# A software-pipelined attention, post-norm and channel-mix block over sixteen batches, with hand-placed semaphores on five engines

A Trainium2 kernel in raw Bass, reviewed for correctness before it was run.

## The reference

~~~python
import numpy as np
import jax
import jax.numpy as jnp
def _softmax(x, axis=-1):
    return jax.nn.softmax(x, axis=axis)
def _gelu(x):
    return jax.nn.gelu(x, approximate=True)
def _silu(x):
    return jax.nn.silu(x)
def _sigmoid(x):
    return jax.nn.sigmoid(x)
def _layernorm(x, axis=-1, eps=1e-05):
    m = jnp.mean(x, axis=axis, keepdims=True)
    v = jnp.var(x, axis=axis, keepdims=True)
    return (x - m) / jnp.sqrt(v + eps)
def _scatter_add(tgt, idx, src, axis=0):
    return tgt.at[idx].add(src)
def _segment_sum(src, seg, n):
    return jax.ops.segment_sum(src, seg, n)
kernel_name = 'mk_seq_postln_d1_jaxref_r8_549e9b'
def setup_inputs(seed: int=0):
    np.random.seed(seed)
    _w = jnp.asarray
    def _L0_attn_setup():
        import jax, jax.numpy as jnp
        import numpy as np
        HEAD_NUM = 16
        NEG_BIG = 1000000.0
        key = jax.random.key(seed)
        ks = jax.random.split(key, 5)
        E = 128
        B, S = (1, 512)
        x = jax.random.normal(ks[0], (B, S, E), dtype=jnp.float32)
        W1 = jax.random.normal(ks[1], (E, 3 * E), dtype=jnp.float32) * (1.0 / np.sqrt(E))
        b1 = jax.random.normal(ks[2], (3 * E,), dtype=jnp.float32) * 0.02
        Wp = jax.random.normal(ks[3], (E, E), dtype=jnp.float32) * (1.0 / np.sqrt(E))
        bp = jax.random.normal(ks[4], (E,), dtype=jnp.float32) * 0.02
        return {'x': x, 'W1': W1, 'b1': b1, 'Wp': Wp, 'bp': bp}
    _L0_attn_in = _L0_attn_setup()
    def _L0_ffn_setup():
        import jax, jax.numpy as jnp
        import numpy as np
        DIM = 128
        def _reference_tuple_inner(x, W_r, W_k, W_v, mu_r, mu_k):
            B, T, C = x.shape
            x_prev = jnp.concatenate([jnp.zeros((B, 1, C), x.dtype), x[:, :-1, :]], axis=1)
            xr = mu_r * x + (1.0 - mu_r) * x_prev
            xk = mu_k * x + (1.0 - mu_k) * x_prev
            r = jax.nn.sigmoid(jnp.einsum('btc,dc->btd', xr, W_r))
            k = jnp.einsum('btc,dc->btd', xk, W_k)
            k_act = jnp.square(jax.nn.relu(k))
            out = r * jnp.einsum('btc,dc->btd', k_act, W_v)
            new_state = x[:, -1, :]
            return (out, new_state)
        key = jax.random.key(seed)
        ks = jax.random.split(key, 6)
        B, T, C = (8, 256, DIM)
        x = jax.random.normal(ks[0], (B, T, C), dtype=jnp.float32)
        s = 1.0 / np.sqrt(C)
        W_r = jax.random.uniform(ks[1], (C, C), jnp.float32, -s, s)
        W_k = jax.random.uniform(ks[2], (C, C), jnp.float32, -s, s)
        W_v = jax.random.uniform(ks[3], (C, C), jnp.float32, -s, s)
        mu_r = jax.random.uniform(ks[4], (C,), jnp.float32)
        mu_k = jax.random.uniform(ks[5], (C,), jnp.float32)
        return {'x': x, 'W_r': W_r, 'W_k': W_k, 'W_v': W_v, 'mu_r': mu_r, 'mu_k': mu_k}
    _L0_ffn_in = _L0_ffn_setup()
    _d = {'L0_attn_x': _L0_attn_in['x'], 'L0_attn_W1': _L0_attn_in['W1'], 'L0_attn_b1': _L0_attn_in['b1'], 'L0_attn_Wp': _L0_attn_in['Wp'], 'L0_attn_bp': _L0_attn_in['bp'], 'L0_ffn_W_r': _L0_ffn_in['W_r'], 'L0_ffn_W_k': _L0_ffn_in['W_k'], 'L0_ffn_W_v': _L0_ffn_in['W_v'], 'L0_ffn_mu_r': _L0_ffn_in['mu_r'], 'L0_ffn_mu_k': _L0_ffn_in['mu_k']}
    _x0 = _d['L0_attn_x']
    _d['L0_attn_x'] = jax.random.normal(jax.random.fold_in(jax.random.key(seed), 1), (16, 512, 128), dtype=_x0.dtype)
    del _x0
    return _d
def reference(L0_attn_x, L0_attn_W1, L0_attn_b1, L0_attn_Wp, L0_attn_bp, L0_ffn_W_r, L0_ffn_W_k, L0_ffn_W_v, L0_ffn_mu_r, L0_ffn_mu_k):
    def _L0_attn_ref(x, W1, b1, Wp, bp):
        import jax, jax.numpy as jnp
        import numpy as np
        HEAD_NUM = 16
        NEG_BIG = 1000000.0
        B, S, E = x.shape
        H = HEAD_NUM
        d = E // H
        dk = jnp.asarray(d, x.dtype) ** 0.5
        h = x @ W1 + b1
        h = jnp.swapaxes(h.reshape(B, S, H, 3 * d), 1, 2)
        q, k, v = (h[..., :d], h[..., d:2 * d], h[..., 2 * d:])
        w = jnp.einsum('bhqd,bhkd->bhqk', q, k) / dk
        mask = jnp.tril(jnp.ones((S, S), dtype=x.dtype))
        w = jax.nn.softmax(w * mask - (1.0 - mask) * NEG_BIG, axis=-1)
        a = jnp.einsum('bhqk,bhkd->bhqd', w, v)
        a = jnp.swapaxes(a, 1, 2).reshape(B, S, E)
        return a @ Wp + bp
    def _L0_ffn_ref(x, W_r, W_k, W_v, mu_r, mu_k):
        import jax, jax.numpy as jnp
        import numpy as np
        DIM = 128
        def _reference_tuple_inner(x, W_r, W_k, W_v, mu_r, mu_k):
            B, T, C = x.shape
            x_prev = jnp.concatenate([jnp.zeros((B, 1, C), x.dtype), x[:, :-1, :]], axis=1)
            xr = mu_r * x + (1.0 - mu_r) * x_prev
            xk = mu_k * x + (1.0 - mu_k) * x_prev
            r = jax.nn.sigmoid(jnp.einsum('btc,dc->btd', xr, W_r))
            k = jnp.einsum('btc,dc->btd', xk, W_k)
            k_act = jnp.square(jax.nn.relu(k))
            out = r * jnp.einsum('btc,dc->btd', k_act, W_v)
            new_state = x[:, -1, :]
            return (out, new_state)
        return _reference_tuple_inner(x, W_r, W_k, W_v, mu_r, mu_k)[0]
    x = L0_attn_x
    x = _layernorm(x + _L0_attn_ref(x, L0_attn_W1, L0_attn_b1, L0_attn_Wp, L0_attn_bp), axis=-1)
    x = _layernorm(x + _L0_ffn_ref(x, L0_ffn_W_r, L0_ffn_W_k, L0_ffn_W_v, L0_ffn_mu_r, L0_ffn_mu_k), axis=-1)
    return x
_drawn_inputs = setup_inputs
def setup_inputs(seed=0):
    import zlib
    import numpy as np
    out = dict(_drawn_inputs(seed))
    spreads = {}
    factors = {'L0_attn_b1': 3.065, 'L0_attn_bp': 2.784, 'L0_ffn_W_r': 3.182, 'L0_ffn_mu_r': 6.298}
    for name, (base, spread) in spreads.items():
        noise = np.random.default_rng([zlib.crc32(name.encode()), seed]).standard_normal(out[name].shape)
        drawn = base * np.exp(spread * noise) if base else spread * noise
        out[name] = jnp.asarray(drawn.astype(out[name].dtype))
    for name, factor in factors.items():
        out[name] = (out[name] * factor).astype(out[name].dtype)
    return out
~~~

## The kernel

A first version; none has passed the check yet.

The kernel computes the whole layer (causal attention, projection, LayerNorm, gated channel mix, LayerNorm) as a six-stage pipeline, X, A, S, T, D and E, in which each step works on up to six neighbouring batches. Scores are formed from three-way bf16 splits of q and k. A cheap first pass finds the row maxima, and they are folded into the second pass as two extra contraction rows. One PSUM bank, `spare`, is shared by thirteen small uses in a fixed order. The steady steps run in a `Fori` loop, and the same step function is unrolled for the fill and the drain.

~~~python
from contextlib import ExitStack
import concourse.bass as bass
from concourse import mybir
F32 = mybir.dt.float32
BF16 = mybir.dt.bfloat16
ACT = mybir.ActivationFunctionType
ALU = mybir.AluOpType
AX_X = mybir.AxisListType.X
P = 128
BATCH, SEQ, E = 16, 512, 128
HEADS, DH = 16, 8
PAIRS = HEADS // 2
BLK = 64
NBLK = SEQ // BLK
TT = SEQ // P
CHUNKS = NBLK // 2 + 1
GROUPS = 2 * CHUNKS
QUARTET = 4
TERMS = 6 * DH
MROWS = 2
LEADING = 3 * DH
PARTS = 3
EPS = 1e-5
MASKED = -1e30
SCALE = DH ** -0.5
C_IDENT, C_SUMS, C_DUP, C_MASK, C_END = 0, 128, 256, 384, 448
OFFSET = {"X": 3, "A": 2, "S": 1, "T": 0, "D": -1, "E": -2}
FIRST_STEP, LOOP_FROM, LOOP_TO, LAST_STEP = -3, 2, 12, 17
SPARE_USES = {
    (0, 0): ("T", "max1"), (0, 1): ("A", "xT"),
    (1, 0): ("A", "q"), (1, 1): ("A", "k"),
    (2, 0): ("E", "key"), (2, 1): ("D", "sums0"),
    (3, 0): ("E", "gate"), (3, 1): ("D", "sums1"),
    (4, 0): ("E", "value"), (4, 1): ("A", "v"),
    (5, 0): ("S", "max0"),
    (6, 0): ("D", "project"),
    (8, 0): ("D", "hT"),
}
def is_static(b):
    return isinstance(b, int)
def active(stage, b):
    return not is_static(b) or 0 <= b + OFFSET[stage] < BATCH
def before(stage, b):
    n = b + OFFSET[stage]
    return min(max(n, 0), BATCH) if is_static(b) else n
def spare_before(b, name=None):
    n = 0
    for stage in ("A", "S", "T", "D", "E"):
        uses = sum(s == stage for s, _ in SPARE_USES.values())
        n = n + uses * before(stage, b)
    for _, (stage, use) in sorted(SPARE_USES.items()):
        if use == name:
            break
        if name is not None and active(stage, b):
            n = n + 1
    return n
def max_chunk(c):
    if c == 0 or c == CHUNKS - 1:
        return [(NBLK - 1 - c, 0, BLK * (NBLK - c))]
    return [(NBLK - 1 - c, 0, BLK * (NBLK - c)), (c - 1, BLK * (NBLK - c), BLK * c)]
def exp_chunk(c):
    if c == 0 or c == CHUNKS - 1:
        return [(c, 0, SEQ - BLK * c)]
    return [(c, 0, SEQ - BLK * c), (NBLK - c, SEQ - BLK * c, BLK * c)]
def block_program(nc, x, W1, b1, Wp, bp, Wr, Wk, Wv, mu_r, mu_k, consts, out):
    with ExitStack() as ctx:
        def sb(name, shape, dt=F32):
            return ctx.enter_context(nc.sbuf_tensor(name, shape, dt))
        def ps(name, shape):
            return ctx.enter_context(nc.psum_tensor(name, shape, F32))
        def sem(name):
            return ctx.enter_context(nc.semaphore(name))
        cst = sb("cst", [P, C_END])
        ident = cst[:, C_IDENT:C_IDENT + P]
        sums_sel = cst[:, C_SUMS:C_SUMS + P]
        dup = sb("dup", [BLK, P], BF16)
        qmask = sb("qmask", [BLK, BLK], BF16)
        w1 = sb("w1", [E, 3 * E])
        w1p = sb("w1p", [E, 3, E])
        wff = sb("wff", [E, 3, E])
        wffT = sb("wffT", [E, 3, E])
        wpp = sb("wpp", [P, 2, E])
        rows = sb("rows", [1, 4 * E])
        rowsp = sb("rowsp", [1, 3, E])
        ones = sb("ones", [1, P])
        bias = sb("bias", [P, 3 * E])
        mus = sb("mus", [P, 2])
        half_power = sb("half_power", [P, TT])
        xa = sb("xa", [P, 2, TT, E])
        xT = sb("xT", [P, SEQ])
        qk = sb("qk", [P, 2, SEQ])
        qk_rest = sb("qk_rest", [P, 2, SEQ])
        qk_parts = sb("qk_parts", [P, 2 * PARTS, SEQ], BF16)
        vnat = sb("vnat", [P, TT, 2, DH * PAIRS])
        qop = sb("qop", [P, 2, PAIRS, SEQ], BF16)
        kop = sb("kop", [P, 2, PAIRS, SEQ], BF16)
        vop = sb("vop", [P, 2, NBLK, 4, DH, PAIRS])
        rowmax = sb("rowmax", [P, 2, PAIRS, NBLK])
        negmax = sb("negmax", [QUARTET * NBLK, P])
        negmax_parts = sb("negmax_parts", [QUARTET * NBLK, MROWS, P], BF16)
        probs = sb("probs", [P, 2, QUARTET, SEQ])
        osum = sb("osum", [P, 2, SEQ])
        inv = sb("inv", [P, 2, SEQ])
        attn = sb("attn", [P, 2, SEQ])
        xres = sb("xres", [P, TT, E])
        xbias = sb("xbias", [P, TT, E])
        y = sb("y", [P, TT, E])
        stats = sb("stats", [P, 2, TT, 6])
        moments = sb("moments", [P, 2, TT, 2])
        vareps = sb("vareps", [P, 2, TT])
        rstd = sb("rstd", [P, 2, TT])
        h = sb("h", [P, 2, TT, E])
        hT = sb("hT", [P, SEQ + 1])
        step_d = sb("step_d", [P, SEQ])
        scaled = sb("scaled", [P, 2, SEQ])
        mixed = sb("mixed", [P, 2, SEQ])
        krelu = sb("krelu", [P, SEQ])
        ksq = sb("ksq", [P, SEQ])
        egate = sb("egate", [P, SEQ])
        egate1 = sb("egate1", [P, SEQ])
        gate = sb("gate", [P, SEQ])
        gated = sb("gated", [P, SEQ])
        z = sb("z", [P, TT, E])
        result = sb("result", [P, TT, E])
        tps = ps("tps", [P, 2, SEQ])
        sps = ps("sps", [P, 2, 2, SEQ])
        ops = ps("ops", [P, SEQ])
        spare = ps("spare", [P, SEQ])
        d_parts = nc.dram_tensor("d_parts", (2, 2, 2, PAIRS, DH, PARTS, SEQ), BF16, kind="Internal").ap()
        d_max = nc.dram_tensor("d_max", (2, MROWS, 2, QUARTET * NBLK, BLK), BF16, kind="Internal").ap()
        weights_in = sem("weights_in")
        wpp_cleared = sem("wpp_cleared")
        kop_cleared = sem("kop_cleared")
        vop_cleared = sem("vop_cleared")
        setup_pe = sem("setup_pe")
        setup_act = sem("setup_act")
        setup_dve = sem("setup_dve")
        armed = sem("armed")
        xa_in = sem("xa_in")
        xres_in = sem("xres_in")
        spare_written = sem("spare_written")
        spare_read = sem("spare_read")
        qk_split = sem("qk_split")
        split_step = sem("split_step")
        qk_copied = sem("qk_copied")
        parts_out = sem("parts_out")
        ops_in = [sem("ops_in0"), sem("ops_in1")]
        vop_in = sem("vop_in")
        s_done = sem("s_done")
        s_reduced = sem("s_reduced")
        max_copied = sem("max_copied")
        max_high = sem("max_high")
        max_split = sem("max_split")
        max_out = sem("max_out")
        max_in = [sem("max_in0"), sem("max_in1")]
        t_done = sem("t_done")
        exp_done = sem("exp_done")
        masked = sem("masked")
        pv_done = sem("pv_done")
        o_copied = sem("o_copied")
        inv_done = sem("inv_done")
        attn_done = sem("attn_done")
        xbias_done = sem("xbias_done")
        stats_done = sem("stats_done")
        moments_done = sem("moments_done")
        vareps_done = sem("vareps_done")
        rstd_done = sem("rstd_done")
        h_done = sem("h_done")
        hT_copied = sem("hT_copied")
        step_done = sem("step_done")
        scaled_done = sem("scaled_done")
        mixed_done = sem("mixed_done")
        krelu_done = sem("krelu_done")
        ksq_done = sem("ksq_done")
        egate_done = sem("egate_done")
        egate1_done = sem("egate1_done")
        gate_done = sem("gate_done")
        z_done = sem("z_done")
        stats2_done = sem("stats2_done")
        moments2_done = sem("moments2_done")
        vareps2_done = sem("vareps2_done")
        rstd2_done = sem("rstd2_done")
        result_done = sem("result_done")
        stored = sem("stored")
        def wait(eng, semaphore, value, alone=True):
            if is_static(value):
                if value > 0:
                    eng.wait_ge(semaphore, value)
            else:
                eng.wait_ge(semaphore, value)
                if alone:
                    eng.wait_ge(armed, 1)
        def run_steps(eng, step):
            for b in range(FIRST_STEP, LOOP_FROM):
                step(b, b % 2)
            with eng.Fori(LOOP_FROM, LOOP_TO, 2) as b:
                step(b, LOOP_FROM % 2)
                step(b + 1, (LOOP_FROM + 1) % 2)
            for b in range(LOOP_TO, LAST_STEP + 1):
                step(b, b % 2)
        block = ctx.enter_context(nc.Block())
        @block.sync
        def _(sp):
            for dst, src in (
                (cst[:], consts),
                (w1[:], W1),
                (wff[:, 0, :], Wr), (wff[:, 1, :], Wk), (wff[:, 2, :], Wv),
                (rows[:, 0:3 * E], b1.rearrange("(o n) -> o n", o=1)),
                (rows[:, 3 * E:], bp.rearrange("(o n) -> o n", o=1)),
                (mus[:, 0:1], mu_r.rearrange("(n o) -> n o", o=1)),
                (mus[:, 1:2], mu_k.rearrange("(n o) -> n o", o=1)),
            ):
                sp.dma_start(dst, src).then_inc(weights_in, 16)
            sp.wait_ge(wpp_cleared, 1)
            for half in range(2):
                for t in range(QUARTET):
                    r = (half * QUARTET + t) * 2 * DH
                    sp.dma_start(wpp[32 * t:32 * t + 2 * DH, half, :], Wp[r:r + 2 * DH, :]).then_inc(weights_in, 16)
            def load_operands(n, batch, par, half):
                prs = slice(QUARTET * half, QUARTET * half + QUARTET)
                for hh in range(2):
                    r = BLK * hh
                    for qk_i, operand, order in ((0, qop, (0, 0, 1)), (1, kop, (2, 1, 2))):
                        src = d_parts[par, qk_i, hh, prs]
                        for i, part in enumerate(order):
                            sp.dma_start(operand[r + DH * i:r + DH * i + DH, par, prs, :],
                                         src[:, :, part, :].rearrange("p d n -> d p n")).then_inc(ops_in[half], 16)
                        sp.dma_start(operand[r + LEADING:r + TERMS, par, prs, :],
                                     src.rearrange("p d t n -> (d t) p n")).then_inc(ops_in[half], 16)
            def load_max(b, stage, par, half, count):
                wait(sp, max_split, count + 1)
                sp.dma_start(d_max[half].rearrange("i h r q -> r i h q"),
                             negmax_parts[:].rearrange("r i (h q) -> r i h q", h=2)).then_inc(max_out, 16)
                wait(sp, max_out, 16 * (count + 1))
                for hh in range(2):
                    r = BLK * hh + TERMS
                    sp.dma_start(qop[r:r + MROWS, par, QUARTET * half:QUARTET * half + QUARTET, :],
                                 d_max[half, :, hh].rearrange("i r q -> i (r q)")).then_inc(max_in[half], 16)
            def step(b, par):
                other = 1 - par
                if active("S", b):
                    wait(sp, pv_done, GROUPS * before("T", b))
                    wait(sp, spare_read, spare_before(b))
                    wait(sp, vop_in, 64 * before("S", b))
                    for half in range(2):
                        for hh in range(2):
                            sp.dma_start(
                                vop[BLK * hh:BLK * hh + BLK, other, :, hh].rearrange(
                                    "k (t two) d p -> k two t (d p)", two=2)[:, half],
                                vnat[BLK * half:BLK * half + BLK, :, hh, :]).then_inc(vop_in, 16)
                if active("S", b):
                    wait(sp, parts_out, 16 * before("A", b))
                    wait(sp, t_done, 4 * GROUPS * before("T", b))
                    load_operands(b, None, other, 1)
                if active("T", b):
                    load_max(b, "T", par, 1, 2 * before("T", b) + 1)
                if active("X", b):
                    wait(sp, spare_written, spare_before(b))
                    wait(sp, xa_in, 16 * before("X", b))
                    sp.dma_start(xa[:, other], x[b + OFFSET["X"]].rearrange("(t p) e -> p t e", p=P)).then_inc(xa_in, 16)
                if active("D", b):
                    wait(sp, xbias_done, before("D", b))
                    sp.dma_start(xres[:], x[b + OFFSET["D"]].rearrange("(t p) e -> p t e", p=P)).then_inc(xres_in, 16)
                if active("A", b):
                    wait(sp, qk_split, before("A", b) + 1)
                    wait(sp, ops_in[0], 256 * before("A", b))
                    wait(sp, ops_in[1], 256 * before("S", b))
                    sp.dma_start(d_parts[par].rearrange("k h p d t n -> (h p d) k t n"),
                                 qk_parts[:].rearrange("r (k t) n -> r k t n", k=2)).then_inc(parts_out, 16)
                if active("S", b):
                    load_max(b, "S", other, 0, 2 * before("S", b))
                if active("A", b):
                    wait(sp, parts_out, 16 * (before("A", b) + 1))
                    if active("T", b):
                        wait(sp, t_done, 4 * GROUPS * before("T", b) + 4 * CHUNKS)
                    load_operands(b, None, par, 0)
                if active("E", b):
                    wait(sp, result_done, before("E", b) + 1)
                    sp.dma_start(out[b + OFFSET["E"]].rearrange("(t p) e -> p t e", p=P), result[:]).then_inc(stored, 16)
            sp.wait_ge(kop_cleared, 1)
            sp.wait_ge(vop_cleared, 2)
            run_steps(sp, step)
            sp.wait_ge(stored, 16 * BATCH)
        @block.tensor
        def _(pe):
            pe.wait_ge(weights_in, 16 * 17)
            for i in range(3):
                last = nc.tensor.transpose(spare[:, E * i:E * i + E], wff[:, i, :], ident)
            last.then_inc(setup_pe, 1)
            pe.wait_ge(setup_act, 1)
            pe.wait_ge(setup_dve, 1)
            for i in range(2):
                nc.tensor.matmul(spare[:, i:i + 1], rowsp[:, i, :], ones[:, 0:1], start=True, stop=True)
            nc.tensor.matmul(spare[:, E:2 * E], ones[:], rowsp[:, 2, :], start=True, stop=True)
            nc.tensor.matmul(spare[:, 2 * E:3 * E], ones[:], rows[:, 3 * E:], start=True, stop=True).then_inc(setup_pe, 1)
            pe.wait_ge(setup_act, 2)
            pe.wait_ge(armed, 1)
            def rowmax_transpose(par, half):
                src = rowmax[:, par, QUARTET * half:QUARTET * half + QUARTET, :].rearrange("p a b -> p (a b)")
                return nc.tensor.transpose(spare[0:QUARTET * NBLK, 0:P], src, ident)
            def tokens_by_weights(tokensT, weights):
                for t in range(TT):
                    last = nc.tensor.matmul(spare[:, P * t:P * t + P], tokensT[:, P * t:P * t + P], weights,
                                            start=True, stop=True)
                return last
            def spare_use(b, par, g, place):
                stage, use = SPARE_USES.get((g, place), (None, None))
                if stage is None or not active(stage, b):
                    return
                wait(pe, spare_read, spare_before(b, use))
                if use == "xT":
                    wait(pe, xa_in, 16 * (before("A", b) + 1))
                    for t in range(TT):
                        last = nc.tensor.transpose(spare[:, P * t:P * t + P], xa[:, par, t, :], ident)
                elif use in ("q", "k"):
                    last = nc.tensor.matmul(spare[:], w1p[:, "qk".index(use), :], xT[:], start=True, stop=True)
                elif use == "v":
                    last = tokens_by_weights(xT, w1p[:, 2, :])
                elif use == "max0":
                    wait(pe, s_reduced, 2 * GROUPS * before("S", b) + GROUPS)
                    last = rowmax_transpose(1 - par, 0)
                elif use == "max1":
                    wait(pe, s_reduced, 2 * GROUPS * (before("T", b) + 1))
                    last = rowmax_transpose(par, 1)
                elif use in ("sums0", "sums1"):
                    half = int(use[-1])
                    wait(pe, o_copied, 2 * before("D", b) + half + 1)
                    last = nc.tensor.matmul(spare[:], sums_sel, osum[:, half, :], start=True, stop=True)
                elif use == "project":
                    wait(pe, attn_done, 2 * (before("D", b) + 1))
                    for t in range(TT):
                        for half in range(2):
                            last = nc.tensor.matmul(spare[:, P * t:P * t + P], attn[:, half, P * t:P * t + P],
                                                    wpp[:, half, :], start=half == 0, stop=half == 1)
                elif use == "hT":
                    wait(pe, h_done, before("D", b) + 1)
                    for t in range(TT):
                        last = nc.tensor.transpose(spare[:, P * t:P * t + P], h[:, 1 - par, t, :], ident)
                elif use == "key":
                    wait(pe, mixed_done, 2 * (before("E", b) + 1))
                    last = nc.tensor.matmul(spare[:], wffT[:, 1, :], mixed[:, 1, :], start=True, stop=True)
                elif use == "gate":
                    last = tokens_by_weights(mixed[:, 0], wffT[:, 0, :])
                elif use == "value":
                    wait(pe, ksq_done, before("E", b) + 1)
                    last = tokens_by_weights(ksq, wffT[:, 2, :])
                last.then_inc(spare_written, 1)
            def t_chunk(b, par, g, i):
                n = 4 * GROUPS * before("T", b) + 4 * g + i
                half, c = divmod(g, CHUNKS)
                if c == 0 and i == 0:
                    wait(pe, max_in[half], 32 * (before("T", b) + 1))
                wait(pe, exp_done, n - 1)
                pair = QUARTET * half + i
                for a, off, w in exp_chunk(c):
                    for hh in range(2):
                        r = slice(BLK * hh, BLK * hh + TERMS + MROWS)
                        last = nc.tensor.matmul(tps[BLK * hh:BLK * hh + BLK, i % 2, off:off + w],
                                                kop[r, par, pair, BLK * a:BLK * a + BLK],
                                                qop[r, par, pair, BLK * a:SEQ], start=True, stop=True)
                last.then_inc(t_done, 1)
            def s_chunk(b, par, g, i):
                n = 2 * GROUPS * before("S", b) + 2 * g + i
                half, c = divmod(g, CHUNKS)
                if c == 0 and i == 0:
                    wait(pe, ops_in[half], 256 * (before("S", b) + 1))
                wait(pe, s_reduced, n - 1)
                for k in range(2):
                    pair = QUARTET * half + 2 * i + k
                    blocks = max_chunk(c)
                    for j, (a, off, w) in enumerate(blocks):
                        for hh in range(2):
                            r = slice(BLK * hh, BLK * hh + LEADING)
                            nc.tensor.matmul(sps[BLK * hh:BLK * hh + BLK, i, k, off:off + w],
                                             qop[r, par, pair, BLK * a:BLK * a + BLK],
                                             kop[r, par, pair, 0:w], start=j == 0, stop=False,
                                             skip_group_check=True)
                    for j, (a, off, w) in enumerate(blocks):
                        last = nc.tensor.matmul(sps[:, i, k, off + w - BLK:off + w], dup[:], qmask[:],
                                                start=False, stop=j == len(blocks) - 1, skip_group_check=True)
                last.then_inc(s_done, 1)
            def pv(entries, par, g):
                half, c = divmod(g, CHUNKS)
                if c == 0:
                    wait(pe, o_copied, 2 * entries + half)
                    if half == 0:
                        wait(pe, vop_in, 64 * (entries + 1))
                wait(pe, masked, GROUPS * entries + g + 1)
                blocks = exp_chunk(c)
                for a, off, w in blocks:
                    for t in range(QUARTET):
                        last = nc.tensor.matmul(ops[32 * t:32 * t + 32, BLK * a:SEQ],
                                                vop[:, par, a, :, :, QUARTET * half + t].rearrange("k s d -> k (s d)"),
                                                probs[:, g % 2, t, off:off + w],
                                                start=c == 0, stop=c == CHUNKS - 1, skip_group_check=True)
                last.then_inc(pv_done, 1)
            def step(b, par):
                for g in range(GROUPS):
                    if active("T", b):
                        t_chunk(b, par, g, 0)
                        t_chunk(b, par, g, 1)
                    spare_use(b, par, g, 0)
                    if active("S", b):
                        s_chunk(b, 1 - par, g, 0)
                    if active("T", b):
                        t_chunk(b, par, g, 2)
                        t_chunk(b, par, g, 3)
                    if active("S", b):
                        s_chunk(b, 1 - par, g, 1)
                    if g == 0 and active("D", b):
                        pv(before("D", b), 1 - par, GROUPS - 1)
                    elif g > 0 and active("T", b):
                        pv(before("T", b), par, g - 1)
                    spare_use(b, par, g, 1)
            run_steps(pe, step)
        @block.scalar
        def _(act):
            act.wait_ge(setup_pe, 1)
            nc.scalar.copy(wffT[:].rearrange("p a b -> p (a b)"), spare[:, 0:3 * E]).then_inc(setup_act, 1)
            act.wait_ge(setup_pe, 2)
            nc.scalar.copy(bias[:, 0:2], spare[:, 0:2])
            nc.scalar.copy(bias[:, E:3 * E], spare[:, E:3 * E]).then_inc(setup_act, 1)
            act.wait_ge(setup_act, 2)
            act.wait_ge(armed, 1)
            def spare_use(b, par, g, place):
                stage, use = SPARE_USES.get((g, place), (None, None))
                if stage is None or not active(stage, b) or use in ("v", "sums0", "sums1", "project", "value"):
                    return
                n = before(stage, b)
                if use in ("max0", "max1"):
                    m = 2 * n + (0 if use == "max0" else 1)
                    wait(act, max_split, m)
                wait(act, spare_written, spare_before(b, use) + 1)
                if use == "xT":
                    ins = nc.scalar.copy(xT[:], spare[:])
                elif use in ("q", "k"):
                    i = "qk".index(use)
                    wait(act, qk_split, n)
                    ins = nc.scalar.activation(qk[:, i, :], spare[:], ACT.Identity, bias=bias[:, i:i + 1])
                elif use in ("max0", "max1"):
                    ins = nc.scalar.activation(negmax[:], spare[0:QUARTET * NBLK, 0:P], ACT.Copy, scale=-1.0)
                elif use == "hT":
                    wait(act, mixed_done, 2 * n)
                    ins = nc.scalar.copy(hT[:, 1:SEQ + 1], spare[:])
                elif use == "key":
                    wait(act, ksq_done, n)
                    ins = nc.scalar.activation(krelu[:], spare[:], ACT.Relu)
                elif use == "gate":
                    wait(act, egate1_done, n)
                    ins = nc.scalar.activation(egate[:], spare[:], ACT.Exp, scale=-1.0)
                ins.then_inc(spare_read, 1)
            def exp_chunk_of(b, g, i):
                n = before("T", b)
                half, c = divmod(g, CHUNKS)
                if i == 0:
                    wait(act, pv_done, GROUPS * n + g - 1)
                wait(act, t_done, 4 * GROUPS * n + 4 * g + i + 1)
                w = SEQ if c < CHUNKS - 1 else SEQ // 2
                nc.scalar.activation(probs[:, g % 2, i, 0:w], tps[:, i % 2, 0:w], ACT.Exp, scale=SCALE)\
                    .then_inc(exp_done, 1)
            def copy_o(n, half):
                wait(act, attn_done, 2 * n + half - 1)
                wait(act, pv_done, GROUPS * n + CHUNKS * (half + 1))
                nc.scalar.copy(osum[:, half, :], ops[:]).then_inc(o_copied, 1)
            def step(b, par):
                for g in range(GROUPS):
                    if active("T", b):
                        exp_chunk_of(b, g, 0)
                        exp_chunk_of(b, g, 1)
                    spare_use(b, par, g, 0)
                    if active("T", b):
                        exp_chunk_of(b, g, 2)
                        exp_chunk_of(b, g, 3)
                    if g == 0 and active("D", b):
                        copy_o(before("D", b), 1)
                    if g == CHUNKS and active("T", b):
                        copy_o(before("T", b), 0)
                    spare_use(b, par, g, 1)
            run_steps(act, step)
        @block.vector
        def _(dve):
            nc.vector.memset(wpp[:], 0.0).then_inc(wpp_cleared, 1)
            nc.vector.memset(ones[:], 1.0)
            nc.vector.memset(kop[:], 1.0).then_inc(kop_cleared, 1)
            nc.vector.memset(hT[:, 0:1], 0.0)
            dve.wait_ge(weights_in, 16 * 17)
            nc.vector.tensor_copy(dup[:], cst[0:BLK, C_DUP:C_DUP + P])
            nc.vector.tensor_copy(qmask[:], cst[0:BLK, C_MASK:C_MASK + BLK])
            for i in range(3):
                order = "c (h p d) -> c h p d" if i < 2 else "c (h d p) -> c h p d"
                nc.vector.tensor_copy(
                    w1p[:, i, :].rearrange(order, h=2, d=DH),
                    w1[:].rearrange("c (p h i d) -> c i h p d", h=2, i=3, d=DH)[:, i])
                last = nc.vector.tensor_copy(
                    rowsp[:, i, :].rearrange(order, h=2, d=DH),
                    rows[:, 0:3 * E].rearrange("c (p h i d) -> c i h p d", h=2, i=3, d=DH)[:, i])
            last.then_inc(setup_dve, 1)
            dve.wait_ge(setup_dve, 1)
            dve.wait_ge(setup_act, 2)
            nc.vector.memset(half_power[:], -0.5).then_inc(armed, 1)
            def reduce_chunk(b, par, g, i):
                n = 2 * GROUPS * before("S", b) + 2 * g + i
                half, c = divmod(g, CHUNKS)
                wait(dve, s_done, n + 1, alone=False)
                pairs = slice(QUARTET * half + 2 * i, QUARTET * half + 2 * i + 2)
                for a, off, w in max_chunk(c):
                    last = nc.vector.reduce_max(rowmax[:, par, pairs, a], sps[:, i, :, off:off + w], axis=AX_X)
                last.then_inc(s_reduced, 1)
            def layer_norm_moments(src, i, n, ready, value, done_stats, done_moments):
                wait(dve, ready, value)
                for t in range(TT):
                    last = nc.vector.bn_stats(out=stats[:, i, t, :], in_=src[:, t, :])
                last.then_inc(done_stats, 1)
                wait(dve, done_stats, n + 1)
                for t in range(TT):
                    last = nc.vector.bn_aggr(out=moments[:, i, t, :], in_=stats[:, i, t, :])
                last.then_inc(done_moments, 1)
            def spare_use(b, par, g, place):
                stage, use = SPARE_USES.get((g, place), (None, None))
                if stage is None or not active(stage, b):
                    return
                n = before(stage, b)
                written = spare_before(b, use) + 1
                if use == "v":
                    wait(dve, vop_in, 64 * before("S", b) + (64 if active("S", b) else 0))
                    wait(dve, spare_written, written)
                    nc.vector.tensor_tensor(
                        vnat[:].rearrange("p t h r -> p t (h r)"), spare[:].rearrange("p (t r) -> p t r", t=TT),
                        bias[:, E:2 * E].unsqueeze(1).to_broadcast([P, TT, E]), ALU.add).then_inc(spare_read, 1)
                elif use in ("sums0", "sums1"):
                    half = int(use[-1])
                    wait(dve, spare_written, written)
                    nc.vector.reciprocal(inv[:, half, :], spare[:]).then_inc(spare_read, 1)
                elif use == "project":
                    wait(dve, xbias_done, n + 1)
                    wait(dve, h_done, n)
                    wait(dve, spare_written, written)
                    nc.vector.tensor_tensor(y[:].rearrange("p t e -> p (t e)"), spare[:],
                                            xbias[:].rearrange("p t e -> p (t e)"), ALU.add).then_inc(spare_read, 1)
                elif use == "value":
                    wait(dve, gate_done, n + 1)
                    wait(dve, z_done, n)
                    wait(dve, spare_written, written)
                    nc.vector.tensor_tensor(gated[:], spare[:], gate[:], ALU.mult).then_inc(spare_read, 1)
            def divide(b, half):
                n = before("D", b)
                wait(dve, spare_read, spare_before(b, f"sums{half}") + 1)
                nc.vector.tensor_tensor(attn[:, half, :], osum[:, half, :], inv[:, half, :], ALU.mult)\
                    .then_inc(attn_done, 1)
            def step(b, par):
                for g in range(GROUPS):
                    if active("S", b):
                        reduce_chunk(b, 1 - par, g, 0)
                    if g in (3, 4) and active("D", b):
                        divide(b, g - 3)
                    if g == 6 and active("E", b):
                        layer_norm_moments(z, 1, before("E", b), z_done, before("E", b) + 1, stats2_done, moments2_done)
                    if g == 7 and active("D", b):
                        layer_norm_moments(y, 0, before("D", b), spare_read, spare_before(b, "project") + 1,
                                           stats_done, moments_done)
                    if g == 4 and active("E", b):
                        n = before("E", b)
                        wait(dve, z_done, n)
                        wait(dve, egate1_done, n + 1)
                        nc.vector.reciprocal(gate[:], egate1[:]).then_inc(gate_done, 1)
                    spare_use(b, par, g, 0)
                    if active("S", b):
                        reduce_chunk(b, 1 - par, g, 1)
                    spare_use(b, par, g, 1)
            run_steps(dve, step)
        @block.gpsimd
        def _(pool):
            nc.gpsimd.memset(vop[:], 0.0).then_inc(vop_cleared, 1)
            pool.wait_ge(vop_cleared, 1)
            for par in range(2):
                for hh in range(2):
                    last = nc.gpsimd.memset(vop[BLK * hh:BLK * hh + BLK, par, :, 2 + hh], 1.0)
            last.then_inc(vop_cleared, 1)
            pool.wait_ge(armed, 1)
            def mask_group(b, g):
                n = before("T", b)
                wait(pool, exp_done, 4 * GROUPS * n + 4 * g + 4)
                for _, off, _ in exp_chunk(g % CHUNKS):
                    for hh in range(2):
                        v = probs[BLK * hh:BLK * hh + BLK, g % 2, :, off:off + BLK]
                        last = nc.gpsimd.affine_select(out=v, in_=v, compare_op=ALU.is_ge, fill=0.0, base=0,
                                                       pattern=[[0, QUARTET], [1, BLK]], channel_multiplier=-1)
                last.then_inc(masked, 1)
            def split_qk(b, i):
                n = before("A", b)
                part = lambda t: qk_parts[:, t:2 * PARTS - t:2 * PARTS - 1 - 2 * t, :]
                if i == 0:
                    wait(pool, spare_read, spare_before(b, "k") + 1)
                    wait(pool, parts_out, 16 * n)
                    nc.gpsimd.tensor_copy(part(0), qk[:]).then_inc(split_step, 1)
                    return
                wait(pool, split_step, 3 * n + i)
                if i == 1:
                    nc.gpsimd.tensor_tensor(qk_rest[:], qk[:], part(0), ALU.subtract).then_inc(split_step, 1)
                elif i == 2:
                    nc.gpsimd.tensor_copy(part(1), qk_rest[:]).then_inc(split_step, 1)
                else:
                    nc.gpsimd.tensor_tensor(part(2), qk_rest[:], part(1), ALU.subtract).then_inc(qk_split, 1)
            def split_max(n, b, use):
                wait(pool, spare_read, spare_before(b, use) + 1)
                wait(pool, max_out, 16 * n)
                nc.gpsimd.tensor_copy(negmax_parts[:, 0, :], negmax[:]).then_inc(max_high, 1)
                wait(pool, max_high, n + 1)
                nc.gpsimd.tensor_tensor(negmax_parts[:, 1, :], negmax[:], negmax_parts[:, 0, :], ALU.subtract)\
                    .then_inc(max_split, 1)
            def normalise(i, n, src, dst, done_moments, done_eps, done_rstd, done):
                wait(pool, done_moments, n + 1)
                nc.gpsimd.tensor_scalar(vareps[:, i, :], moments[:, i, :, 1], EPS, None, ALU.add).then_inc(done_eps, 1)
                wait(pool, done_eps, n + 1)
                nc.gpsimd.tensor_tensor(rstd[:, i, :], vareps[:, i, :], half_power[:], ALU.pow).then_inc(done_rstd, 1)
                wait(pool, done_rstd, n + 1)
                for t in range(TT):
                    last = nc.gpsimd.tensor_scalar(dst[:, t, :], src[:, t, :], moments[:, i, t, 0:1],
                                                   rstd[:, i, t:t + 1], ALU.subtract, ALU.mult)
                last.then_inc(done, 1)
            def mix(b):
                n = before("D", b)
                wait(pool, spare_read, spare_before(b, "hT") + 1)
                nc.gpsimd.tensor_tensor(step_d[:], hT[:, 1:SEQ + 1], hT[:, 0:SEQ], ALU.subtract).then_inc(step_done, 1)
                wait(pool, step_done, n + 1)
                for i in range(2):
                    nc.gpsimd.tensor_scalar(scaled[:, i, :], step_d[:], mus[:, i:i + 1], None, ALU.mult)\
                        .then_inc(scaled_done, 1)
                for i in range(2):
                    wait(pool, scaled_done, 2 * n + i + 1)
                    nc.gpsimd.tensor_tensor(mixed[:, i, :], scaled[:, i, :], hT[:, 0:SEQ], ALU.add)\
                        .then_inc(mixed_done, 1)
            def step(b, par):
                for g in range(GROUPS):
                    if active("T", b):
                        mask_group(b, g)
                    if g == 0 and active("T", b):
                        split_max(2 * before("T", b) + 1, b, "max1")
                    if g == 2 and active("E", b):
                        n = before("E", b)
                        wait(pool, spare_read, spare_before(b, "key") + 1)
                        nc.gpsimd.tensor_tensor(ksq[:], krelu[:], krelu[:], ALU.mult).then_inc(ksq_done, 1)
                    if g == 3 and active("E", b):
                        n = before("E", b)
                        wait(pool, spare_read, spare_before(b, "gate") + 1)
                        nc.gpsimd.tensor_scalar(egate1[:], egate[:], 1.0, None, ALU.add).then_inc(egate1_done, 1)
                    if g in (2, 3, 4, 5) and active("A", b):
                        split_qk(b, g - 2)
                    if g == 4 and active("E", b):
                        n = before("E", b)
                        wait(pool, spare_read, spare_before(b, "value") + 1)
                        nc.gpsimd.tensor_tensor(z[:].rearrange("p t e -> p (t e)"), gated[:],
                                                h[:, par].rearrange("p t e -> p (t e)"), ALU.add).then_inc(z_done, 1)
                    if g == 5 and active("S", b):
                        split_max(2 * before("S", b), b, "max0")
                    if g == 5 and active("D", b):
                        n = before("D", b)
                        wait(pool, xres_in, 16 * (n + 1))
                        wait(pool, h_done, n)
                        nc.gpsimd.tensor_tensor(xbias[:], xres[:],
                                                bias[:, 2 * E:3 * E].unsqueeze(1).to_broadcast([P, TT, E]),
                                                ALU.add).then_inc(xbias_done, 1)
                    if g == 6 and active("E", b):
                        n = before("E", b)
                        wait(pool, stored, 16 * n)
                        normalise(1, n, z, result, moments2_done, vareps2_done, rstd2_done, result_done)
                    if g == 7 and active("D", b):
                        normalise(0, before("D", b), y, h[:, 1 - par], moments_done, vareps_done, rstd_done, h_done)
                    if g == 8 and active("D", b):
                        mix(b)
            run_steps(pool, step)
def shape_constants(np):
    c = np.zeros((P, C_END), np.float32)
    c[:, C_IDENT:C_IDENT + P] = np.eye(P)
    for r in range(P):
        c[r + 2 * DH if r % 32 < 2 * DH else r, C_SUMS + r] = 1.0
    c[0:BLK, C_DUP:C_DUP + P] = np.tile(np.eye(BLK), (1, 2))
    c[0:BLK, C_MASK:C_MASK + BLK] = np.triu(np.full((BLK, BLK), MASKED), 1)
    return c
INPUTS = ["L0_attn_x", "L0_attn_W1", "L0_attn_b1", "L0_attn_Wp", "L0_attn_bp",
          "L0_ffn_W_r", "L0_ffn_W_k", "L0_ffn_W_v", "L0_ffn_mu_r", "L0_ffn_mu_k"]
def kernel(**inputs):
    import numpy as np
    import concourse.bacc as bacc
    from concourse.bass_utils import run_bass_kernel_spmd
    nc = bacc.Bacc("TRN2", target_bir_lowering=False, num_devices=1)
    arrays = {name: np.ascontiguousarray(inputs[name]) for name in INPUTS}
    arrays["shape_constants"] = shape_constants(np)
    args = [nc.dram_tensor(name, a.shape, mybir.dt.from_np(a.dtype), kind="ExternalInput").ap()
            for name, a in arrays.items()]
    args.append(nc.dram_tensor("out", (BATCH, SEQ, E), F32, kind="ExternalOutput").ap())
    block_program(nc, *args)
    return run_bass_kernel_spmd(nc, [arrays], core_ids=[0]).results[0]["out"]
~~~

## The check

The check is the build for the chip, then a run in the instruction-level simulator with its race detector on. The run must end, and the outputs must be finite and agree with the reference within bounds. The ways it can end:

A. it passes
B. a data race: two accesses to the same memory (SBUF, PSUM or DRAM) that nothing orders, a PSUM bank conflict among them
C. a semaphore race: a wait that different increments can meet, or an increment or clear that is not ordered with a wait and can change what the wait sees
D. deadlock or hang: instructions wait on each other for ever, whether the build finds the cycle, the simulator stops, or the run times out
E. NaN or inf turns up in an output or on the way
F. wrong values: finite, but they differ from the reference by more than the check allows
G. a read of memory that was never written or still holds another tile's data, or an access out of bounds
H. the build refuses the kernel: no space, an operand or instruction that the hardware rules do not allow, or a check of the builder such as low-precision accumulation
I. the chip stops the program with an error

## The review, before the run

**Space.** The eight PSUM banks are all used: `tps` 2, `sps` 4, `ops` 1, `spare` 1. SBUF comes to about 155 KiB per partition, which fits.

**Layouts.**
- The slices in `part` give q parts at 0, 1, 2 and k parts at 5, 4, 3. The orders `(0, 0, 1)` and `(2, 1, 2)` plus the `(d t)` rows therefore give the six intended products.
- `exp_chunk` covers key blocks 0; 1, 7; 2, 6; 3, 5; 4. `max_chunk` covers the query blocks with matching widths.
- `sums_sel`, the rows of `wpp` and the column orders of `w1p` agree with heads numbered 2·pair + h.

**PSUM accumulation.** In `sps` only `j == 0` starts, once per pair of quadrants. The second block lands on clear bits, and the mask matmul adds where bits are set. In `ops`, chunk 0 spans all 512 columns with one start per quadrant. Both are safe.

**Reuse of buffers.**
- `tps`: `exp_done >= n - 1` covers index n-2.
- `sps`: `s_reduced >= n - 1` covers index n-2.
- `probs`: `GROUPS * n + g - 1` covers group g-2.
- `ops`: `o_copied` guards each half.
- `osum`: `attn_done` at `2 * n + half - 1` is exact.
- `vnat` and `vop`: `vop_in` and `pv_done` cover them.
- `spare` is strictly serial through `spare_written` and `spare_read`, although ACT and DVE both increment the latter.
- `hT`, `mixed`, `y`, `z`, `gate` and `result` each have a wait or a chain through the next consumer.

**Deadlock.** Following SP, PE, ACT, DVE and Pool through a full step finds each wait served by work earlier in the step or in the previous step. The hT path (project, moments, normalise, transpose, mix) closes without a cycle.

**Numerics.** The max split into two bf16 parts cancels between numerator and sum. Gate logits have a spread near 8, so `Exp` stays finite. The row sums are positive.

**DMA semaphores.** The Trainium skill, in "DMA: Bandwidth & Descriptors", says that DMAs in flight together on one semaphore can fill each other's counts. Most streams here are serialised before the next issue:
- `xa_in`, `vop_in`, `max_out`, `parts_out` and `ops_in[0]` have an SP wait.
- `max_in`, `xres_in` and `stored` are ordered through their consumer.

`ops_in[1]` is the exception. `load_operands(b, None, other, 1)` issues 16 DMAs, worth 256. Before it stand `wait(sp, parts_out, 16 * before("A", b))` and `wait(sp, t_done, 4 * GROUPS * before("T", b))`. From step 1 on, `t_done` shows that PE finished the previous step's T chunks. PE had therefore passed the earlier `wait(pe, ops_in[half], ...)` for half 1.

At b = 0, `before("T", 0)` is 0, so both the `t_done` and the `pv_done` waits vanish. The remaining SP waits are:
- `spare_read >= 9`, whose ninth read is `max0` at (5, 0) of step -1. PE issues that before its half-1 S chunk.
- `vop_in >= 64`.
- `parts_out >= 32`.
- From step -1, `max_split >= 1`, which needs only half 0.

None of these shows that PE has passed its half-1 wait for batch 0. Batch 1's sixteen loads can then raise `ops_in[1]` while PE in step -1, g = 5 waits for 256. Fifteen loads of batch 0 and one of batch 1 would satisfy that wait.

The explicit `wait(sp, ops_in[1], 256 * before("S", b))` stands later, in the A block, after the new loads are issued, so it does not close the gap. In real timing batch 0 lands long before, so values would probably be right. Only a checker that follows ordering would object. This is the place that deserves the least trust.

**Smaller doubts.**
- The `qop` max load pairs a (2, 4, 512) destination with a (2, 2048) source, which a strict builder could refuse.
- `affine_select` on partitions 64–127 assumes that the channel index starts at the operand's first partition.

Chances: A 27%, B 8%, C 46%, D 3%, E 1%, F 5%, G 2%, H 7%, I 1%.

Forecast: C

## The result

The version failed with a semaphore race.

~~~text
SemaphoreRace: SP (I-151) increments semaphore 117:ops_in1 from 256 to 272 and is not ordered after PE (I-876)'s wait for it >= 256, which can be met by SP (I-100) (incremented it to 16), SP (I-101) (incremented it to 32), SP (I-102) (incremented it to 48), SP (I-103) (incremented it to 64), SP (I-104) (incremented it to 80), SP (I-105) (incremented it to 96), SP (I-106) (incremented it to 112), SP (I-107) (incremented it to 128), SP (I-108) (incremented it to 144), SP (I-109) (incremented it to 160), SP (I-110) (incremented it to 176), SP (I-111) (incremented it to 192), SP (I-112) (incremented it to 208), SP (I-113) (incremented it to 224), SP (I-114) (incremented it to 240), SP (I-115) (incremented it to 256) and also by SP (I-101) (incremented it to 32), SP (I-102) (incremented it to 48), SP (I-103) (incremented it to 64), SP (I-104) (incremented it to 80), SP (I-105) (incremented it to 96), SP (I-106) (incremented it to 112), SP (I-107) (incremented it to 128), SP (I-108) (incremented it to 144), SP (I-109) (incremented it to 160), SP (I-110) (incremented it to 176), SP (I-111) (incremented it to 192), SP (I-112) (incremented it to 208), SP (I-113) (incremented it to 224), SP (I-114) (incremented it to 240), SP (I-115) (incremented it to 256) and this update: on hardware the [cut]
~~~

## The repair

A later version passed the same check. Against the failing version:

~~~diff
--- before.py
+++ after.py
@@ -155,6 +155,7 @@
         max_in = [sem("max_in0"), sem("max_in1")]
         t_done = sem("t_done")
         exp_done = sem("exp_done")
+        masked_first = sem("masked_first")
         masked = sem("masked")
         pv_done = sem("pv_done")
         o_copied = sem("o_copied")
@@ -187,9 +188,10 @@
                 if value > 0:
                     eng.wait_ge(semaphore, value)
             else:
-                eng.wait_ge(semaphore, value)
+                value = eng.to_reg(value)
                 if alone:
                     eng.wait_ge(armed, 1)
+                eng.wait_ge(semaphore, value)
         def run_steps(eng, step):
             for b in range(FIRST_STEP, LOOP_FROM):
                 step(b, b % 2)
@@ -239,7 +241,14 @@
             def step(b, par):
                 other = 1 - par
                 if active("S", b):
-                    wait(sp, pv_done, GROUPS * before("T", b))
+                    wait(sp, parts_out, 16 * before("A", b))
+                    wait(sp, t_done, 4 * GROUPS * before("T", b))
+                    wait(sp, s_done, 2 * GROUPS * before("S", b))
+                    load_operands(b, None, other, 1)
+                if active("T", b):
+                    load_max(b, "T", par, 1, 2 * before("T", b) + 1)
+                if active("S", b):
+                    wait(sp, pv_done, GROUPS * before("T", b) + (1 if active("T", b) else 0))
                     wait(sp, spare_read, spare_before(b))
                     wait(sp, vop_in, 64 * before("S", b))
                     for half in range(2):
@@ -248,14 +257,8 @@
                                 vop[BLK * hh:BLK * hh + BLK, other, :, hh].rearrange(
                                     "k (t two) d p -> k two t (d p)", two=2)[:, half],
                                 vnat[BLK * half:BLK * half + BLK, :, hh, :]).then_inc(vop_in, 16)
-                if active("S", b):
-                    wait(sp, parts_out, 16 * before("A", b))
-                    wait(sp, t_done, 4 * GROUPS * before("T", b))
-                    load_operands(b, None, other, 1)
-                if active("T", b):
-                    load_max(b, "T", par, 1, 2 * before("T", b) + 1)
                 if active("X", b):
-                    wait(sp, spare_written, spare_before(b))
+                    wait(sp, spare_written, spare_before(b, "xT") + 1 if active("A", b) else spare_before(b))
                     wait(sp, xa_in, 16 * before("X", b))
                     sp.dma_start(xa[:, other], x[b + OFFSET["X"]].rearrange("(t p) e -> p t e", p=P)).then_inc(xa_in, 16)
                 if active("D", b):
@@ -273,6 +276,8 @@
                     wait(sp, parts_out, 16 * (before("A", b) + 1))
                     if active("T", b):
                         wait(sp, t_done, 4 * GROUPS * before("T", b) + 4 * CHUNKS)
+                    if active("S", b):
+                        wait(sp, s_done, 2 * GROUPS * before("S", b) + GROUPS)
                     load_operands(b, None, par, 0)
                 if active("E", b):
                     wait(sp, result_done, before("E", b) + 1)
@@ -483,6 +488,11 @@
             nc.vector.memset(ones[:], 1.0)
             nc.vector.memset(kop[:], 1.0).then_inc(kop_cleared, 1)
             nc.vector.memset(hT[:, 0:1], 0.0)
+            dve.wait_ge(vop_cleared, 1)
+            for par in range(2):
+                for hh in range(2):
+                    last = nc.vector.memset(vop[BLK * hh:BLK * hh + BLK, par, :, 2 + hh], 1.0)
+            last.then_inc(vop_cleared, 1)
             dve.wait_ge(weights_in, 16 * 17)
             nc.vector.tensor_copy(dup[:], cst[0:BLK, C_DUP:C_DUP + P])
             nc.vector.tensor_copy(qmask[:], cst[0:BLK, C_MASK:C_MASK + BLK])
@@ -571,21 +581,18 @@
         @block.gpsimd
         def _(pool):
             nc.gpsimd.memset(vop[:], 0.0).then_inc(vop_cleared, 1)
-            pool.wait_ge(vop_cleared, 1)
-            for par in range(2):
-                for hh in range(2):
-                    last = nc.gpsimd.memset(vop[BLK * hh:BLK * hh + BLK, par, :, 2 + hh], 1.0)
-            last.then_inc(vop_cleared, 1)
             pool.wait_ge(armed, 1)
             def mask_group(b, g):
                 n = before("T", b)
                 wait(pool, exp_done, 4 * GROUPS * n + 4 * g + 4)
-                for _, off, _ in exp_chunk(g % CHUNKS):
-                    for hh in range(2):
-                        v = probs[BLK * hh:BLK * hh + BLK, g % 2, :, off:off + BLK]
-                        last = nc.gpsimd.affine_select(out=v, in_=v, compare_op=ALU.is_ge, fill=0.0, base=0,
+                for hh in range(2):
+                    if hh == 1:
+                        wait(pool, masked_first, GROUPS * n + g + 1)
+                    for _, off, _ in exp_chunk(g % CHUNKS):
+                        v = probs[0:BLK * (hh + 1), g % 2, :, off:off + BLK]
+                        last = nc.gpsimd.affine_select(out=v, in_=v, compare_op=ALU.is_ge, fill=0.0, base=BLK * hh,
                                                        pattern=[[0, QUARTET], [1, BLK]], channel_multiplier=-1)
-                last.then_inc(masked, 1)
+                    last.then_inc((masked_first, masked)[hh], 1)
             def split_qk(b, i):
                 n = before("A", b)
                 part = lambda t: qk_parts[:, t:2 * PARTS - t:2 * PARTS - 1 - 2 * t, :]
~~~

## Which parts matter

Each of these was run through the same check:

- the repair without its part at lines 190 to 193 (from `eng.wait_ge(semaphore, value)`) of the failing version: passed the check
- the repair without its part at lines 276 to 276 (from `load_operands(b, None, par, 0)`) of the failing version: passed the check
- only the part of the repair at lines 242 to 258 (from `wait(sp, pv_done, GROUPS * before("T", b))`) of the failing version: failed with a data race ("RaceCondition: Serialization hazard (Pool instruction with Q7 core 0 reading SBUF partitions 64-79 then Pool instruction with Q7 core 4 reading SBUF partitions 64-79): the earlier instruction is Pool instruction #32 and engine Pool is only synchronized with Pool instructions through #23 when the current instruction issues; two Q7 cores both reading, or both writing, the same 16 SBUF partitions at the same time can corrupt data and hang the Pool engine (seen on trn2 hardware). Make the Pool engine wait for the earlier instruction's completion before it is")
- only the part of the repair at lines 486 to 486 (from `dve.wait_ge(weights_in, 16 * 17)`) of the failing version: failed with a data race ("RaceCondition: Single-core race (core 0) / WRITE(vop) without proper synchronization with prior op WRITE(vop) which is DVE instruction #5, but this WRITE is only synchronized with DVE instructions through #0. / Prior Instruction I-6888 : DVE Memset wait:S[vop_cleared]>=1 out=[dt.float32@vop_set+128:[[4096, 64], [256, 8], [1, 64]]] mode=Const constant=1065353216 ")
- the repair without its part at lines 486 to 486 (from `dve.wait_ge(weights_in, 16 * 17)`) of the failing version: deadlocked ("DeadlockException: Deadlock detected! / simulate(): machine quiescent with 62 timeline(s) still parked — deadlock: /   core 0 I-5533: parked on SemWait { wait: SyncWait { sync_type: semaphore, id: 110, ant_name: Some("spare_written"), wait_mode: sem_ge_imm, wait_value: Some(1), wait_reg: None }, receive_overhead_ns: 8 }")
- the repair without its part at lines 574 to 588 (from `pool.wait_ge(vop_cleared, 1)`) of the failing version: failed with a data race ("RaceCondition: Single-core race (core 0) / WRITE(vop) without proper synchronization with prior op WRITE(vop) which is DVE instruction #5, but this WRITE is only synchronized with DVE instructions through #0. / Prior Instruction I-6924 : DVE Memset wait:S[vop_cleared]>=1 out=[dt.float32@vop_set+128:[[4096, 64], [256, 8], [1, 64]]] mode=Const constant=1065353216 ")

## Why

The semaphore is `ops_in[1]`. SP raises it with the sixteen DMAs of `load_operands(b, None, other, 1)`, which add 16 × 16 = 256 per batch. PE tests it once per batch, in `s_chunk` at half 1, chunk 0, which is g = 5: `wait(pe, ops_in[half], 256 * (before("S", b) + 1))`.

Stage S has offset 1, so batch 0 runs at step -1. SP's sixteen loads there, I-100 to I-115, take the count from 0 to 256, and PE I-876 waits for 256. At step 0, SP issues batch 1's loads. The first is I-151, which takes the count from 256 to 272.

Nothing orders I-151 after I-876. The SP waits that come before it in step 0 are:
- `wait(sp, pv_done, GROUPS * before("T", b))`: `before("T", 0)` is 0, so no wait is emitted.
- `wait(sp, spare_read, spare_before(b))`: A gives 4 × 2 and S gives 1, so the value is 9. The ninth read is `max0`. PE issues it at (5, 0) of step -1, just before the half-1 `s_chunk` that holds I-876.
- `wait(sp, vop_in, 64 * before("S", b))`: 64, raised by other DMAs.
- `wait(sp, parts_out, 16 * before("A", b))`: 32, also from other DMAs.
- `wait(sp, t_done, 4 * GROUPS * before("T", b))`: 0 again, so no wait.

SP's own `wait(sp, ops_in[1], 256 * before("S", b))` stands further down, in the A block, after the loads are issued. So batch 1's first load could add its 16 while PE's wait for 256 was still open. Fifteen old loads plus one new one also make 256, which is the second set in the message: I-101 to I-115 "and this update".

From step 1 on, `t_done` is at least 40. PE has then finished the previous step's g = 9 T chunks, which follow that step's wait at g = 5. The hole is therefore only at step 0, where the T terms are zero.

The line that cures it is `wait(sp, s_done, 2 * GROUPS * before("S", b))`, placed before the load. At step 0 it needs 20, and `s_done` rises by 2 in each of ten groups. The value 20 means PE has finished batch 0's S pass and is past I-876. This is a real ordering, and does more than quiet the checker.

The part that holds this line, run alone, no longer reported the semaphore race. It stopped on a Pool Q7 hazard instead. That run stopped early and cannot exclude a later report on this semaphore; the count above speaks against one, and the full repair passed. The same part also moves the loads earlier and strengthens the `pv_done` and `spare_written` waits. No run separates these from the `s_done` wait, and the arithmetic does not need them.

The second `s_done` wait, before `load_operands(b, None, par, 0)`, and the `to_reg` change are each not needed for the check: with either one left out, the repair passed.

The Pool parts concern a second fault. The only Pool reads that start at partition 64 are those of `affine_select` on `probs[BLK * hh:BLK * hh + BLK, ...]`. The repair starts every select at partition 0 and adds `masked_first`. The change at 486 and the one at 574 to 588 also move the writing of ones into `vop` from Pool to DVE, so they depend on each other. With both sets of memsets present there is a race on `vop`. With neither, the count stays at 1, SP's `sp.wait_ge(vop_cleared, 2)` never passes, and the run deadlocks. Whether Pool's ones memsets were themselves faulty is not settled.

A smaller cure would be to move SP's own `ops_in[1]` wait above the half-1 load (not run). It would leave the Pool hazard in place.

## On a chip

The Trainium skill's page "DMA: Bandwidth & Descriptors" says that DMAs in flight on one semaphore can fill each other's counts, and reports stale reads from this on trn2. The code puts five groups of S work between the two sets of loads, so a bad run is unlikely here.

## The review in hindsight

The review named the semaphore, the load, the step and the letter. What decided it was evaluating SP's waits at b = 0 with real numbers: "`before("T", 0)` is 0, so both the `t_done` and the `pv_done` waits vanish". It then traced `spare_read >= 9` to `max0`, which PE issues just before the half-1 S chunk. "Fifteen loads of batch 0 and one of batch 1 would satisfy that wait" is the second set in the tool's message. It also saw that SP's own `ops_in[1]` wait came too late.

One real gap lies behind the first failure. Its list of reused buffers says of `probs` only that "`GROUPS * n + g - 1` covers group g-2", and its doubt about `affine_select` was the channel index. It did not ask whether Pool instructions that start at partition 64 are ordered against Pool instructions over all partitions. `v = probs[BLK * hh:BLK * hh + BLK, ...]` shows the odd start. That two Q7 cores then serve the same partitions became plain only from the tool message of the run with one part.

## What to carry to other kernels

In a pipeline unrolled for its fill, evaluate every wait at the first steps: a count multiplied by a stage's zero finished batches emits no wait, even where that stage is active (T is at step 0), and an ordering that the steady state relies on may be missing there. Before a second batch of DMAs raises a semaphore, find the wait that proves the consumer has passed its test for the first batch, or that the producer has seen the full first count. It must stand before the issue in code order. Fixing the first report may uncover another fault, as the Pool hazard did here.
